# A change to a kernel

A Trainium2 kernel in raw Bass. Each change is traced through the code before it is run; then its result is given, and at the end why.

## The inputs

From the reference program:

~~~python
kernel_name = 'mk_vit_tower_d2_tok_img256_r4_6ba091'
~~~

The reference program's inputs, by name, type and shape:

~~~text
x: float32 [64, 3, 224, 224]
L0_tok_W: float32 [64, 768]
L0_tok_b: float32 [64]
L0_attn_Wq: float32 [512, 64]
L0_attn_Wk: float32 [64, 64]
L0_attn_Wv: float32 [64, 64]
L0_attn_Wo: float32 [64, 512]
L0_ffn_Wg: float32 [8, 64]
L0_ffn_bg: float32 [8]
L0_ffn_W1: float32 [8, 256, 64]
L0_ffn_b1: float32 [8, 256]
L0_ffn_W2: float32 [8, 64, 256]
L0_ffn_b2: float32 [8, 64]
L1_attn_ln1_g: float32 [64]
L1_attn_ln1_b: float32 [64]
L1_attn_Wx: float32 [64, 256]
L1_attn_bx: float32 [256]
L1_attn_Wq: float32 [32, 4]
L1_attn_Wk: float32 [32, 4]
L1_attn_Wv: float32 [32, 32]
L1_attn_Wo: float32 [256, 64]
L1_attn_bo: float32 [64]
L1_attn_ln2_g: float32 [64]
L1_attn_ln2_b: float32 [64]
L1_attn_W1: float32 [64, 256]
L1_attn_b1: float32 [256]
L1_attn_W2: float32 [256, 64]
L1_attn_b2: float32 [64]
L1_ffn_attention_mask: float32 [8, 1, 1, 1024]
L1_ffn_wr: float32 [64, 1]
L1_ffn_br: float32 [1]
L1_ffn_w1: float32 [64, 256]
L1_ffn_b1: float32 [256]
L1_ffn_w2: float32 [256, 64]
L1_ffn_b2: float32 [64]
~~~

## The kernel

This version passes the check below. Parts that the changes do not touch are left out, as marked.

~~~python
from contextlib import ExitStack
import numpy as np
import concourse.bass as bass
from concourse import mybir
F32 = mybir.dt.float32
F32R = mybir.dt.float32r
ALU = mybir.AluOpType
ACT = mybir.ActivationFunctionType
AX_X = mybir.AxisListType.X
C = 64
PATCH = 16
SIDE = 14
TOK = SIDE * SIDE
CH = TOK // 2
G = 4
PAIR = 2 * TOK
IMG_ROW = 64
HALF_PX = PATCH // 2
QUADS = 8
HEADS = 8
EXPERTS = 8
EP = EXPERTS // 2
HCH = 2 * EXPERTS
# ... lines 24 to 29 stand in the diff
DEPTH1 = 4
WO_AFTER = 2
DEPTH = 5
def at_least(eng, sem, value):
    if isinstance(value, int) and value <= 0:
        return
    eng.wait_ge(sem, value)
def wait_apart(eng, waits, sem, value):
    at_least(eng, sem, value)
    if not isinstance(value, int):
        eng.sem_inc(waits, 1)
class Links:
    def __init__(self, eng, sem, j, n):
        self.eng, self.sem, self.base, self.n, self.k = eng, sem, j * n, n, 0
    def mark(self, ins):
        self.k += 1
        ins.then_inc(self.sem, 1)
    def wait(self):
        self.eng.wait_ge(self.sem, self.base + self.k)
    def link(self, ins):
        self.mark(ins)
        self.wait()
# ... lines 52 to 56 left out
def vit_tower(nc, a, out):
    B = a["x"].shape[0]
    NP = B // 2
    with ExitStack() as ctx:
        def sb(name, shape, dt=F32):
            return ctx.enter_context(nc.sbuf_tensor(name, shape, dt))
        def sem(name):
            return ctx.enter_context(nc.semaphore(name))
        bank = [ctx.enter_context(nc.psum_tensor(f"bank{i}", [128, 512], F32)) for i in range(8)]
        v_dram = nc.dram_tensor("v_scratch", (NP, 2, C, TOK), F32, kind="Internal").ap()
        ctx_dram = nc.dram_tensor("ctx_scratch", (NP, 2, TOK, HEADS * C), F32, kind="Internal").ap()
        ident = sb("ident", [128, 128])
        ident2 = sb("ident2", [128, C])
        pick = sb("pick", [C, EP, 2, C])
        pick_r = sb("pick_r", [C, EP, 2 * C], F32R)
        tie_tok = sb("tie_tok", [CH, 2, TOK])
        tie_exp = sb("tie_exp", [CH, EXPERTS, EXPERTS])
        eps = sb("eps", [CH, G])
        half = sb("half", [CH, G])
# ... lines 76 to 79 left out
        wg_hi, wg_lo = sb("wg_hi", [128, EXPERTS], F32R), sb("wg_lo", [128, EXPERTS], F32R)
# ... lines 81 to 105 left out
        bg_b = sb("bg_b", [CH, EXPERTS])
# ... lines 107 to 109 left out
        wv_n, wg_n = sb("wv_n", [C, 2 * C]), sb("wg_n", [EXPERTS, 2 * C])
# ... lines 111 to 117 left out
        h_t = sb("h_t", [128, TOK])
# ... lines 119 to 125 left out
        v_lin = sb("v_lin", [128, TOK])
# ... lines 127 to 131 left out
        psum_ = [sb(f"psums{c}", [CH, HEADS]) for c in range(2)]
        rsum = [sb(f"rsum{c}", [CH, HEADS]) for c in range(2)]
        prob = [sb(f"prob{c}", [128, HEADS * TOK]) for c in range(2)]
        prob_t = [sb(f"prob_t{c}", [128, 2 * HEADS * CH]) for c in range(2)]
        ctx_sb = [sb(f"ctx_sb{c}", [CH, HEADS * C]) for c in range(2)]
        ctx_r = [sb(f"ctx_r{m}", [128, 4, TOK]) for m in range(2)]
        hid = sb("hid", [128, 2, 4, PAIR])
        x_px = hid[:, :, :, :].rearrange("p a b t -> p (a b t)").rearrange("p (m q t) -> p m q t", m=2, q=HALF_PX)
        w1_n = hid[:, :, :, :].rearrange("p a b t -> p (a b t)")[:, 0:HCH * 2 * C].rearrange("p (q c) -> p q c", q=HCH)
        w2_n = prob_t[1][:, 0:EP * 256].rearrange("p (q n) -> p q n", q=EP)
        wtok_n = prob[0][0:C, 0:3 * PATCH * PATCH]
        wq_n = prob[1][0:C, 0:2 * HEADS * C].rearrange("p (n c) -> p n c", n=HEADS)
# ... lines 144 to 150 stand in the diff
        gsum = sb("gsum", [CH, G])
        comb = sb("comb", [CH, G, EXPERTS])
        comb2 = sb("comb2", [CH, G, C])
        comb_t = sb("comb_t", [C, PAIR], F32R)
        comb_b = prob[0][:, :].rearrange("p (q t) -> p q t", q=EP)
        prod = prob[1][:, :].rearrange("p (q t) -> p q t", q=EP)
        x_m, x_l1, x_l2, x_l3 = (x_parts[:, k * PAIR:(k + 1) * PAIR] for k in range(4))
        turned = prob_t[0][0:CH, 0:3 * G * 2 * C].rearrange("p (k g d c) -> p k g d c", k=3, g=G, d=2)
        y_m, y_2, x4 = (turned[:, k] for k in range(3))
        tie_w = prob_t[1][0:CH, 0:G * TOK].rearrange("p (g t) -> p g t", g=G)
        w_b = prob_t[1][0:CH, G * TOK:G * TOK + PAIR]
        base3 = prob_t[1][0:CH, G * TOK + PAIR:G * TOK + PAIR + G * C].rearrange("p (g c) -> p g c", g=G)
        fx, h4, o_t, o_sb = (ctx_sb[k // 2][:, :].rearrange("p (k g c) -> p k g c", k=2, g=G)[:, k % 2] for k in range(4))
        hid2, hid3 = (ctx_r[m][:, :, :].rearrange("p (k m) t -> p k (m t)", k=2) for m in range(2))
        x3 = sb("x3", [CH, G, C])
        x3b = sb("x3b", [CH, G, C])
# ... lines 167 to 173 stand in the diff
        q_t = sb("q_t", [C, 2, CH])
        kx = sb("kx", [C + 1, 2, 32])
        m_t = sb("m_t", [C, 2, LH, LR])
        m_bd = sb("m_bd", [C, 2, C])
        base2 = sb("base2", [CH, G, C])
        w_i = sb("w_i", [CH, G])
        rank_w = sb("rank_w", [CH, G])
        w_sel = sb("w_sel", [CH, G])
        S = {}
        def sems(names):
            for n in names.split():
                S[n] = sem(n)
        sems("w_first w_loaded consts_ready zeroed setup_mm setup_done setup_link")
        for n in NORMS:
            sems(f"ln_{n} pow_{n}")
        sems("x_ld0 x_ld1 x_spread tok_ready tok_stored h0_ready h0_stored xt_ready xt_stored v_ready v_stored "
# ... lines 190 to 196 stand in the diff
        sems("l2_xt l2_hi l2_split l2_ff l2_gelu l2_out l2_h4 l2_base")
        sems("l3_xt l3_hi l3_split l3_w l3_wb l3_wi l3_wis l3_rank l3_ff l3_gelu l3_out l3_t l3_mul l3_fin l3_base "
             "l3_stored")
        v_ld = (S["v_ld0"], S["v_ld1"])
        x_ld = (S["x_ld0"], S["x_ld1"])
        ctx_wr, ctx_ld = (S["ctx_wr0"], S["ctx_wr1"]), (S["ctx_ld0"], S["ctx_ld1"])
        GATE_LINKS, KLINKS, QLINKS = 12, 3, 6
        SETUP = ["tok0", "tok1", "a0", "a1", "wv", "wo", "wg", "w1_0", "w1_1", "w1_2", "w1_3", "w2_0", "w2_1",
                 "wx", "bfull", "wqk", "qb", "kb", "vt", "u0", "u1", "u2", "u3", "b1m"]
        idx = {n: k for k, n in enumerate(SETUP)}
        def sbank(name):
            return bank[idx[name] % 8]
        def g_cols(g):
            c, m = g // 2, g % 2
            return slice(m * TOK + c * CH, m * TOK + (c + 1) * CH)
# ... lines 212 to 229 left out
        def weight_loads():
# ... lines 231 to 233 left out
            for k in range(2):
                w = slice(k * C, (k + 1) * C)
# ... lines 236 to 258 left out
            for i in range(4):
                r = slice(LD * i, LD * (i + 1))
# ... lines 261 to 276 left out
        def _(sp):
# ... lines 278 to 292 left out
            def read_ctx(j, m):
# ... lines 294 to 296 left out
                src = ctx_dram[j, m].rearrange("s n -> (s n)").rearrange("(k p t) -> p k t", k=4, t=TOK)
# ... lines 298 to 307 left out
                def at(lag, step, *args):
                    if live(lag):
                        step(i - lag, *args)
# ... lines 311 to 316 left out
                at(2, read_v, 1)
                at(2, read_v, 0)
                at(3, write_ctx, 2)
                at(3, write_ctx, 3)
                at(3, read_ctx, 0)
            run_lagged(sp, NP, DEPTH1, body1)
            for j in range(0, NP):
                sp.wait_ge(S["l3_fin"], j + 1)
                for c in range(2):
                    dst = out.rearrange("(j m) (c p) d -> j c p m d", m=2, c=2)[j, c]
                    sp.dma_start(dst, o_sb[:, 2 * c:2 * c + 2, :]).then_inc(S["l3_stored"], 16)
            sp.wait_ge(S["l3_stored"], 32 * NP)
# ... lines 329 to 335 stand in the diff
            nc.gpsimd.affine_select(out=ident[:], in_=ident[:], compare_op=ALU.not_equal, fill=1.0, base=0,
                                    pattern=[[-1, 128]], channel_multiplier=1).then_inc(S["consts_ready"], 1)
            nc.gpsimd.affine_select(out=tie_tok[:], in_=tie_tok[:], compare_op=ALU.is_gt, fill=0.0, base=0,
                                    pattern=[[CH, 2], [-1, TOK]], channel_multiplier=1).then_inc(S["consts_ready"], 1)
            nc.gpsimd.affine_select(out=tie_exp[:], in_=tie_exp[:], compare_op=ALU.is_gt, fill=0.0, base=0,
                                    pattern=[[1, 8], [-1, 8]], channel_multiplier=0).then_inc(S["consts_ready"], 1)
            for k, base in ((10, 0), (12, -C)):
                pool.wait_ge(S["consts_ready"], k)
                nc.gpsimd.affine_select(out=pick[:], in_=pick[:], compare_op=ALU.not_equal, fill=1.0,
                                        base=base // 2, pattern=[[-2, EP], [-1, 2], [0, C]],
                                        channel_multiplier=1).then_inc(S["consts_ready"], 1)
                nc.gpsimd.affine_select(out=ident2[:], in_=ident2[:], compare_op=ALU.not_equal, fill=1.0, base=base,
                                        pattern=[[-1, C]], channel_multiplier=1).then_inc(S["consts_ready"], 1)
            def rstd_pow(j, n):
                pool.wait_ge(S[f"ln_{n}"], LN[n] * j + 2)
                at_least(pool, S[f"pow_{n}"], POW[n] * j)
                nc.gpsimd.tensor_tensor(ve[n][:, :], mv[n][:, :, 1], eps[:, :], ALU.add).then_inc(S[f"pow_{n}"], 1)
                pool.wait_ge(S[f"pow_{n}"], POW[n] * j + 1)
                nc.gpsimd.tensor_tensor(rstd[n][:, :], ve[n][:, :], half[:, :], ALU.pow).then_inc(S[f"pow_{n}"], 1)
            def norm_apply(j, n):
                tt = nc.gpsimd.tensor_tensor
                scale = rstd[n][:, :].unsqueeze(2).to_broadcast([CH, G, C])
# ... lines 358 to 365 left out
                tt(dst[:, :, :], h[:, j], mv[n][:, :, 0:1].to_broadcast([CH, G, C]),
                   ALU.subtract).then_inc(S[f"pow_{n}"], 1)
                pool.wait_ge(S[f"pow_{n}"], POW[n] * j + 3)
                if n == "3":
                    tt(x3[:, :, :], x3[:, :, :], scale, ALU.mult).then_inc(S["ln_3"], 1)
                else:
                    at_least(pool, S["xm_t"], j)
                    for k in range(2):
                        tt(y_m[:, :, k, :], centred[:, :, :], scale, ALU.mult).then_inc(S["ln_m"], 1)
            def finish_pair(j):
# ... lines 376 to 378 left out
                nc.gpsimd.tensor_tensor(o_sb[:, :, :], o_t[:, :, :], base3[:, :, :], ALU.add).then_inc(S["l3_fin"], 1)
            pool.wait_ge(S["consts_ready"], 14)
            def spread_x(j, k):
                m, half = k // 2, k % 2
# ... lines 383 to 389 left out
                dst = x_px[IMG_ROW * half:IMG_ROW * (half + 1), m, :, :].rearrange("p q (r c) -> p r c q", r=SIDE)
                nc.gpsimd.tensor_copy(dst, src[:, :, :, HALF_PX * half:HALF_PX * (half + 1)])\
                    .then_inc(S["x_spread"], 1)
            def pow_a(j):
                pool.wait_ge(S["x_spread"], min(4 * j + 5, 4 * NP))
                rstd_pow(j, "a")
            def body1(i, live):
                def at(lag, step, *args):
                    if live(lag):
                        step(i - lag, *args)
                at(2, spread_x, 1)
                at(2, spread_x, 2)
                at(2, spread_x, 3)
                at(1, spread_x, 0)
# ... lines 404 to 417 stand in the diff
                    pool.wait_ge(S["prod_sum"], 3 * j + ep - 1)
                nc.gpsimd.tensor_tensor(prod[:, 0, :], prod[:, 0, :], prod[:, ep, :],
                                        ALU.add).then_inc(S["prod_sum"], 1)
            def base_mlp(j):
                pool.wait_ge(S["l1_fx"], j + 1)
                at_least(pool, S["l2_h4"], j)
                nc.gpsimd.tensor_tensor(base2[:, :, :], h[:, j], fx[:, :, :], ALU.add).then_inc(S["l2_base"], 1)
                pool.wait_ge(S["l2_base"], 2 * j + 1)
                nc.gpsimd.tensor_tensor(base2[:, :, :], base2[:, :, :],
                                        mb2_b[:, :].unsqueeze(1).to_broadcast([CH, G, C]),
                                        ALU.add).then_inc(S["l2_base"], 1)
            def base_ffn(j):
                pool.wait_ge(S["ln_6"], LN["6"] * (j + 1))
                at_least(pool, S["l3_fin"], j)
                nc.gpsimd.tensor_tensor(base3[:, :, :], x4[:, :, 0, :], h4[:, :, :], ALU.add).then_inc(S["l3_base"], 1)
            def base_attn(j):
                pool.wait_ge(S["ln_3"], LN["3"] * (j + 1))
                at_least(pool, S["l1_fx"], j)
                nc.gpsimd.tensor_tensor(x3b[:, :, :], x3[:, :, :],
                                        bo_b[:, :].unsqueeze(1).to_broadcast([CH, G, C]),
# ... lines 438 to 444 stand in the diff
            def body(i, live):
                def at(lag, step, *args):
                    if live(lag):
                        step(i - lag, *args)
                at(5, base_ffn)
                at(2, rstd_pow, "3")
                at(2, norm_apply, "3")
                at(4, rstd_pow, "6")
                at(2, rstd_pow, "4")
                at(3, rstd_pow, "5")
                at(0, rstd_pow, "m")
                at(3, base_mlp)
                at(0, norm_apply, "m")
                at(1, sum_experts, 1)
                at(2, base_attn)
                at(5, route)
# ... lines 461 to 467 stand in the diff
            pe.wait_ge(S["w_first"], 16 * N_FIRST)
            pe.wait_ge(S["consts_ready"], 14)
            def begin(name, *needs):
                at_least(pe, S["setup_done"], idx[name] - 7)
                for n in needs:
                    pe.wait_ge(S["setup_done"], idx[n] + 1)
            def done(ins):
                ins.then_inc(S["setup_mm"], 1)
            def mm(o, l, r, start=True, stop=True):
                return nc.tensor.matmul(o, l, r, start=start, stop=stop)
            def flat(t):
                return t[:, :, :, :].rearrange("p g k c -> p g (k c)")
            w_view = wtok_n.rearrange("e (k q) -> e q k", q=PATCH)
            for b in range(2):
                begin(f"tok{b}")
                o = sbank(f"tok{b}")[0:48, :].rearrange("p (q e) -> p q e", e=C)
                for q in range(8):
                    last = nc.tensor.transpose(o[:, q, :], w_view[:, 8 * b + q, :], ident[0:C, 0:C])
# ... lines 486 to 492 left out
            done(nc.tensor.transpose(sbank("wv")[:, 0:C], wv_n[:, :], ident[0:C, 0:C]))
            begin("wo")
            for k in range(4):
                last = nc.tensor.transpose(sbank("wo")[:, k * C:(k + 1) * C], wo_n[:, k * 128:(k + 1) * 128],
                                           ident[0:C, 0:C])
            done(last)
            begin("wg")
            done(nc.tensor.transpose(sbank("wg")[:, 0:EXPERTS], wg_n[:, :], ident[0:EXPERTS, 0:EXPERTS]))
            for b in range(4):
                begin(f"w1_{b}")
                for k in range(4):
                    last = nc.tensor.transpose(sbank(f"w1_{b}")[:, k * 128:(k + 1) * 128],
                                               w1_n[:, 4 * b + k, :], ident[:, :])
                done(last)
            for b in range(2):
                begin(f"w2_{b}")
                for k in range(4):
                    ep, hc = 2 * b + k // 2, k % 2
                    last = nc.tensor.transpose(sbank(f"w2_{b}")[:, k * 128:(k + 1) * 128],
                                               w2_n[:, ep, hc * 128:(hc + 1) * 128], ident[:, :])
# ... lines 513 to 515 left out
            for k in range(2):
                last = nc.tensor.transpose(sbank("wx")[:, k * C:(k + 1) * C], wx_n[:, k * 128:(k + 1) * 128],
                                           ident[0:C, 0:C])
# ... lines 519 to 530 left out
            for k in range(2):
                last = mm(sbank("qb")[0:CH, 0:32], wxa[:, k, C:C + 1].to_broadcast([128, CH]), bdq[:, k, :],
# ... lines 533 to 542 left out
            for i in range(4):
                begin(f"u{i}", "vt")
                r = slice(LD * i, LD * (i + 1))
# ... lines 546 to 556 left out
            def tok_part(j, q0, q1):
# ... lines 558 to 561 left out
                for q in range(q0, q1):
                    for m in range(2):
                        last = mm(bank[0][m * C:(m + 1) * C, 0:TOK], w_tok[:, q, :], x_px[:, m, q, :],
# ... lines 565 to 567 left out
            def h0_turn(j):
                pe.wait_ge(S["tok_stored"], j + 1)
                for c in range(2):
                    last = nc.tensor.transpose(bank[0][0:CH, 256 + c * 128:256 + (c + 1) * 128],
                                               h_t[:, c * CH:(c + 1) * CH], ident[:, :])
                last.then_inc(S["h0_ready"], 1)
            def turn_norm(y, o, ln, j, ready):
                pe.wait_ge(S[ln], LN[ln[3:]] * (j + 1))
                for g in range(G):
                    last = nc.tensor.transpose(o[:, g_cols(g)], y[:, g, 0:2 * C], ident[0:CH, 0:CH])
                last.then_inc(S[ready], 1)
            def v_mm(j):
                pe.wait_ge(S["xt_stored"], j + 1)
                for m in range(2):
                    r = slice(m * C, (m + 1) * C)
                    last = mm(bank[0][r, 0:TOK], wv_t[r, :], x_a[j % 2][r, m * TOK:(m + 1) * TOK])
                last.then_inc(S["v_ready"], 1)
            def g_mm(j, k):
                pe.wait_ge(S["xt_stored"], j + 1)
                free_slot(pe, "g", j, k)
                for odd, b in enumerate(slot_banks("g", j, k)):
                    r = slice(odd * C, (odd + 1) * C)
                    mm(bank[b][:, 0:PAIR], a_w[r, k, :], x_a[j % 2][r, :]).then_inc(S["g_ready"], 1)
            def scores(j, q):
# ... lines 592 to 596 left out
                for i in range(2):
                    for odd in range(2):
                        r = slice(odd * C, (odd + 1) * C)
                        last = mm(bank[banks[odd]][0:CH, i * TOK:(i + 1) * TOK],
                                  g_sb[j % 2][r, 2 * hh + i, m * TOK + c * CH:m * TOK + (c + 1) * CH],
                                  x_a[j % 2][r, m * TOK:(m + 1) * TOK])
# ... lines 603 to 605 left out
            def turn_probs(j, u, k):
# ... lines 607 to 612 left out
                for q in range(4):
                    last = nc.tensor.transpose(bank[PT_BANK[t % 2]][0:CH, q * CH:(q + 1) * CH],
                                               p[:, 4 * hh + q, tc * CH:(tc + 1) * CH], ident[0:CH, 0:CH])
# ... lines 616 to 628 left out
            def turn_ctx(j, u):
                pe.wait_ge(S["pv_kept"], 4 * j + u + 1)
                for q in range(4):
                    last = nc.tensor.transpose(bank[7][0:CH, q * 128:(q + 1) * 128], ctx_t[:, q * CH:(q + 1) * CH],
                                               ident[:, :])
# ... lines 634 to 649 left out
                def at(lag, step, *args):
                    if live(lag):
                        step(i - lag, *args)
# ... lines 653 to 698 left out
            def gate_mm(j):
                pe.wait_ge(S["xm_split"], j + 1)
                for g in range(G):
                    o = bank[4][0:CH, PAIR + g * EXPERTS:PAIR + (g + 1) * EXPERTS]
                    mm(o, x_m[:, g_cols(g)], wg_hi[:, :], start=True, stop=False)
                    last = mm(o, x_m[:, g_cols(g)], wg_lo[:, :], start=False, stop=True)
                last.then_inc(S["gate_ready"], 1)
            def turn_gate(j):
                wait_apart(pe, S["pe_waits"], S["gate_link"], GATE_LINKS * (j + 1))
                for g in range(G):
                    last = nc.tensor.transpose(bank[4][0:C, g_cols(g)], comb2[:, g, :], ident[0:CH, 0:CH])
                last.then_inc(S["comb_ready"], 1)
            def spread_gate(j, ep):
                if ep == 0:
                    pe.wait_ge(S["comb_stored"], j + 1)
                else:
                    pe.wait_ge(S["cb_stored"], EP * j + ep)
                mm(bank[4][:, 0:PAIR], pick_r[:, ep, :], comb_t[:, :]).then_inc(S["cb_ready"], 1)
            def ff1(j, u):
                for q in (2 * u, 2 * u + 1):
                    if q == 0:
                        pe.wait_ge(S["xm_split"], j + 1)
                    at_least(pe, S["relu_done"], HCH * j + q - 1)
                    mm2(bank[q % 2][:, 0:PAIR], w1_hi[:, q, :], w1_lo[:, q, :], x_m[:, :]).then_inc(S["ff1_ready"], 1)
# ... lines 723 to 732 left out
            def moe_out(j):
                pe.wait_ge(S["prod_sum"], 3 * j + 3)
                for g in range(G):
                    last = mm(bank[2][0:CH, g * C:(g + 1) * C], prod[:, 0, g_cols(g)], ident2[:, :])
                last.then_inc(S["moe_ready"], 1)
            def l1_k(j):
                pe.wait_ge(S["l1_split"], j + 1)
                mm2(bank[5][0:32, 0:PAIR], wqk_hi[:, 32:64], wqk_lo[:, 32:64], x_l1[:, :]).then_inc(S["l1_k"], 1)
            def l1_q(j):
                pe.wait_ge(S["l1_kb"], j + 1)
                for g in range(G):
                    o = bank[5][0:CH, g * 32:(g + 1) * 32]
                    mm(o, x_l1[:, g_cols(g)], wqk_hi[:, 0:32], start=True, stop=False)
# ... lines 746 to 752 stand in the diff
                                               kl[:, m, c * CH:(c + 1) * CH], ident[0:32, 0:32])
                last.then_inc(S["l1_kt"], 1)
            def l1_g(j):
                pe.wait_ge(S["l1_kts"], j + 1)
                for m in range(2):
                    for c in range(2):
                        last = mm(bank[5][0:C + 1, 256 + m * 32:256 + (m + 1) * 32], n3[:, 2 * c + m, C:2 * C + 1],
                                  k_t[:, 2 * c + m, :], start=(c == 0), stop=(c == 1))
                last.then_inc(S["l1_g"], 1)
            def l1_qt(j):
                pe.wait_ge(S["l1_gs"], j + 1)
                wait_apart(pe, S["pe_waits"], S["l1_qlink"], QLINKS * (j + 1))
                q = ql[:, :, :].rearrange("p (c n) r -> p c (n r)", c=2)
                for c in range(2):
                    last = nc.tensor.transpose(bank[5][0:C, c * CH:(c + 1) * CH], q[:, c, :], ident[0:CH, 0:CH])
# ... lines 768 to 772 left out
            def l1_mt(j):
                wait_apart(pe, S["pe_waits"], S["l1_ms"], j + 1)
                nc.tensor.transpose(bank[5][0:C, 384:384 + C], m_t[:, :, :, :].rearrange("p m n r -> p (m n r)"),
                                    ident[0:C, 0:C]).then_inc(S["l1_mt"], 1)
            def l1_attn(j):
                pe.wait_ge(S["l1_mts"], 2 * (j + 1))
                pe.wait_ge(S["l1_qts"], j + 1)
                for c in range(2):
                    last = mm(bank[5][0:CH, c * 128:(c + 1) * 128], q_t[:, c, :],
                              m_bd[:, :, :].rearrange("p m o -> p (m o)"))
# ... lines 783 to 800 left out
            def l3_wi(j):
                wait_apart(pe, S["pe_waits"], S["l3_wb"], j + 1)
                for g in range(G):
                    last = nc.tensor.transpose(bank[7][0:CH, 400 + g:401 + g], w_b[0:1, g_cols(g)], ident[0:1, 0:1])
                last.then_inc(S["l3_wi"], 1)
            def turn_xm(j):
                at_least(pe, S["cb_stored"], EP * j)
                turn_norm(flat(y_m), bank[4], "ln_m", j, "xm_t")
# ... lines 809 to 829 left out
                def at(lag, step, *args):
                    if live(lag):
                        step(i - lag, *args)
# ... lines 833 to 873 left out
        def _(act):
# ... lines 875 to 883 left out
            def exps(j, u, k):
# ... lines 885 to 890 left out
                for i in range(2):
                    n = 4 * (k // 2) + 2 * i + k % 2
                    last = nc.scalar.activation(prob[c][0:CH, n * TOK:(n + 1) * TOK],
                                                bank[b][0:CH, i * TOK:(i + 1) * TOK], ACT.Exp,
# ... lines 895 to 910 left out
            def store_tok(j):
                act.wait_ge(S["tok_ready"], j + 1)
                at_least(act, S["h0_ready"], j)
                nc.scalar.activation(h_t[:, :], bank[0][:, 0:TOK], ACT.Identity,
# ... lines 915 to 918 left out
                def at(lag, step, *args):
                    if live(lag):
                        step(i - lag, *args)
# ... lines 922 to 952 left out
            def relu(j, q):
                ep = q // 4
                act.wait_ge(S["ff1_ready"], HCH * j + q + 1)
# ... lines 956 to 959 left out
            def store_comb(j):
                act.wait_ge(S["comb_ready"], j + 1)
                at_least(act, S["cb_ready"], EP * j)
                nc.scalar.activation(comb_t[:, :], bank[4][0:C, 0:PAIR], ACT.Copy).then_inc(S["comb_stored"], 1)
            def store_gate(j, ep):
                act.wait_ge(S["cb_ready"], EP * j + ep + 1)
                at_least(act, S["prod_done"], EP * (j - 1) + ep + 1)
                nc.scalar.activation(comb_b[:, ep, :], bank[4][:, 0:PAIR], ACT.Copy).then_inc(S["cb_stored"], 1)
            def k_bias_add(j):
                act.wait_ge(S["l1_k"], j + 1)
                at_least(act, S["l1_kt"], j)
                nc.scalar.activation(kl[:, :, :], bank[5][0:32, 0:PAIR].rearrange("p (m t) -> p m t", m=2),
                                     ACT.Identity, bias=k_bias[:, :]).then_inc(S["l1_kb"], 1)
            def k_exp(j):
                act.wait_ge(S["l1_klink"], KLINKS * j + 1)
                for m in range(2):
                    last = nc.scalar.activation(kl[:, m, :], kl[:, m, :], ACT.Exp, bias=kmax[:, m:m + 1],
                                                accum_out=ksum[:, m:m + 1])
                last.then_inc(S["l1_kexp"], 1)
            def q_exp(j):
                act.wait_ge(S["l1_qlink"], QLINKS * j + 3)
                nc.scalar.activation(ql[:, :, :], ql[:, :, :], ACT.Exp).then_inc(S["l1_qexp"], 1)
            def gate_exp(j):
                act.wait_ge(S["gate_link"], GATE_LINKS * j + 3)
# ... lines 984 to 990 stand in the diff
                act.wait_ge(S[ff], 2 * j + k + 1)
                if k == 0:
                    at_least(act, S[out_sem], j)
                nc.scalar.activation(hid_t[:, k, :], bank[b][:, 0:PAIR], func,
                                     bias=bias[:, k:k + 1]).then_inc(S[done], 1)
            def l2_gelu(j, k):
                gelu(j, k, 6, "l2_ff", "l2_gelu", hid2, m1_bias, ACT.Gelu, "l2_out")
            def l3_gelu(j, k):
                gelu(j, k, 7, "l3_ff", "l3_gelu", hid3, fb1_c, ACT.Gelu_apprx_tanh, "l3_out")
            def hi_xm(j):
                hi_part(j, x_m, 4, "xm_t", "xm_hi", "ff1_ready", HCH * j)
# ... lines 1002 to 1007 left out
            def body2(i, live):
                def at(lag, step, *args):
                    if live(lag):
                        step(i - lag, *args)
# ... lines 1012 to 1029 left out
                at(0, gate_exp)
# ... lines 1031 to 1047 left out
        def _(dve):
            V = nc.vector
            def tt(o, x, y, op):
                return V.tensor_tensor(o, x, y, op)
# ... lines 1052 to 1054 left out
            for t in (w_tok[:], bdq[:], bdk[:], bdv[:], m_bd[:]):
                zero.mark(V.memset(t, 0.0))
            zero.mark(V.memset(comb2[:], 0.0))
            zero.mark(V.memset(n3[:, :, 2 * C:2 * C + 1], 1.0))
            zero.mark(V.memset(g1_aug[C:C + 1, :], 1.0))
            zero.wait()
            dve.wait_ge(S["consts_ready"], 14)
            zero.mark(V.tensor_copy(pick_r[:, :, :], pick[:, :, :, :].rearrange("p q r d -> p q (r d)")))
# ... lines 1063 to 1067 left out
            def split(hi, lo, src, scalar):
                zero.link(V.tensor_scalar(hi, src, scalar, None, ALU.mult))
                return V.scalar_tensor_tensor(out=lo, in0=src, scalar=scalar, in1=hi.bitcast(F32), op0=ALU.mult,
                                              op1=ALU.subtract)
# ... lines 1072 to 1075 left out
            scale = float(np.float32(1.0) / np.sqrt(HEADS).astype(np.float32))
            for b in range(2):
                start(f"a{b}")
                for r in range(2):
                    p = slice(r * C, (r + 1) * C)
                    own = sbank(f"a{b}")[p, 256 * r:256 * (r + 1)].rearrange("p (n c) -> p n c", n=2)[:, :, 0:C]
                    last = V.tensor_scalar(a_w[p, b, :].rearrange("p (n c) -> p n c", n=2), own, scale, None, ALU.mult)
                    if r == 0:
                        zero.mark(last)
# ... lines 1085 to 1091 left out
            finish(split(wg_hi[:, :], wg_lo[:, :], sbank("wg")[:, 0:EXPERTS], 1.0))
            for b in range(4):
                start(f"w1_{b}")
                w = slice(4 * b, 4 * b + 4)
# ... lines 1096 to 1102 left out
            for i in range(4):
                r = slice(LD * i, LD * (i + 1))
                for k in range(2):
                    n = 4 * k + i
                    zero.mark(V.tensor_copy(bdq[r, k, n * LR:(n + 1) * LR], q1_n[r, :]))
                    zero.mark(V.tensor_copy(bdk[r, k, n * LR:(n + 1) * LR], k1_n[r, :]))
                zero.mark(V.tensor_copy(bdv[r, r], v1_n[r, :]))
            zero.wait()
            start("wx")
            wx_t = sbank("wx")[:, 0:2 * C].rearrange("p (k c) -> p k c", k=2)
            zero.mark(V.tensor_copy(wx_dup[:, :, 0:C], wx_t))
            zero.mark(V.tensor_copy(wx_dup[:, :, C:2 * C], wx_t))
            finish(V.tensor_copy(wxa[:, :, 0:C], wx_t))
            start("bfull")
            finish(tt(wxa[:, :, C], sbank("bfull")[:, 0:2], bx_c[:, :], ALU.add))
# ... lines 1118 to 1125 left out
            for i in range(4):
                start(f"u{i}")
                finish(V.tensor_scalar(u_w[:, i::4, :],
                                       sbank(f"u{i}")[0:C + 1, 0:2 * C].rearrange("p (k o) -> p k o", k=2),
                                       g1_aug[:, 0:1], None, ALU.mult))
            start("b1m")
            zero.mark(tt(m1_bias[:, :], sbank("b1m")[:, 0:2], mb1_c[:, :], ALU.add))
            split_m = split(m1_hi[:, :], m1_lo[:, :], m1_n[:, :], g2_dup[:, 0:1])
            zero.mark(split_m)
            zero.mark(split(f1_hi[:, :], f1_lo[:, :], f1_n[:, :], 1.0))
            zero.link(V.tensor_copy(wr_hi[:, :], wr_n[:, 0:1].to_broadcast([128, CH])))
            finish(tt(wr_lo[:, :], wr_n[:, 0:1].to_broadcast([128, CH]), wr_hi[:, :].bitcast(F32), ALU.subtract))
            zero.wait()
            V.engine_nop().then_inc(S["setup_done"], 1)
            def ln_stats(n, j, src, ready, ready_at):
# ... lines 1141 to 1146 left out
                L.mark(last)
# ... lines 1148 to 1150 left out
                L.mark(last)
            def ln_apply(n, j, src, dst, free=None, free_at=0):
# ... lines 1153 to 1155 left out
                for g in range(G):
                    o, x = dst(g), src(g)
                    if len(o.shape) == 3:
                        x = x.unsqueeze(1).to_broadcast([CH, 2, C])
                    last = V.tensor_scalar(o, x, mv[n][:, g, 0:1], rstd[n][:, g:g + 1], ALU.subtract, ALU.mult)
                last.then_inc(S[f"ln_{n}"], 1)
            def lo_part(j, dst, b, hi, split_sem):
                dve.wait_ge(S[hi], j + 1)
                tt(dst[C:128, :], bank[b][C:128, 0:PAIR], dst[C:128, :].bitcast(F32),
                   ALU.subtract).then_inc(S[split_sem], 1)
# ... lines 1166 to 1182 left out
            def invert_sums(j, u):
# ... lines 1184 to 1186 left out
                V.reciprocal(rsum[c][:, :], psum_[c][:, :]).then_inc(S["recip_done"], 1)
            def normalise(j, u):
# ... lines 1189 to 1192 left out
                tt(ctx_sb[c][:, :].rearrange("p (h q d) -> p h q d", h=2, q=4),
                   bank[7][0:CH, :].rearrange("p (q h d) -> p h q d", h=2, q=4),
                   rsum[c][:, :].rearrange("p (h q) -> p h q", h=2).unsqueeze(3).to_broadcast([CH, 2, 4, C]),
                   ALU.mult).then_inc(S["ctx_norm"], 1)
# ... lines 1197 to 1200 left out
            def store_v(j):
                dve.wait_ge(S["v_ready"], j + 1)
                at_least(dve, S["v_written"], 16 * j)
                V.tensor_copy(v_lin[:, :], bank[0][:, 0:TOK]).then_inc(S["v_stored"], 1)
            def add_attention(j):
                dve.wait_ge(S["wo_ready"], j + 1)
                dve.wait_ge(S["h0_stored"], j + 1)
                tt(h[:, j], bank[0][0:CH, 0:256].rearrange("p (g c) -> p g c", g=G), h[:, j],
                   ALU.add).then_inc(S["wo_added"], 1)
# ... lines 1210 to 1218 left out
                def at(lag, step, *args):
                    if live(lag):
                        step(i - lag, *args)
# ... lines 1222 to 1263 left out
            def weigh(j, ep):
                dve.wait_ge(S["ff2_ready"], EP * j + ep + 1)
                dve.wait_ge(S["cb_stored"], EP * j + ep + 1)
                if ep == 0:
                    at_least(dve, S["moe_ready"], j)
                V.scalar_tensor_tensor(out=prod[:, ep, :], in0=bank[2 + ep % 2][:, 0:PAIR], scalar=b2_c[:, ep:ep + 1],
                                       in1=comb_b[:, ep, :], op0=ALU.add, op1=ALU.mult).then_inc(S["prod_done"], 1)
            def gate_scores(j):
                L = Links(dve, S["gate_link"], j, GATE_LINKS)
                dve.wait_ge(S["gate_ready"], j + 1)
                L.link(tt(gs[:, :, :], bank[4][0:CH, PAIR:PAIR + 32].rearrange("p (g e) -> p g e", g=G),
                          bg_b[:, :].unsqueeze(1).to_broadcast([CH, G, EXPERTS]), ALU.add))
                L.link(V.tensor_reduce(gmax[:, :], gs[:, :, :], AX_X, ALU.max, negate=True))
# ... lines 1277 to 1288 stand in the diff
                                              op0=ALU.is_lt, op1=ALU.mult))
                L.link(V.tensor_reduce(gsum[:, :], gexp[:, :, :], AX_X, ALU.add))
                L.link(V.reciprocal(gmax[:, :], gsum[:, :]))
                L.link(tt(comb[:, :, :], gexp[:, :, :], gmax[:, :].unsqueeze(2).to_broadcast([CH, G, EXPERTS]),
                          ALU.mult))
                at_least(dve, S["comb_ready"], j)
                L.link(V.tensor_copy(comb2[:, :, 0:EXPERTS].bitcast(F32R), comb[:, :, :]))
                L.mark(tt(comb2[:, :, 32:32 + EXPERTS], comb[:, :, :], comb2[:, :, 0:EXPERTS], ALU.subtract))
                L.end()
            def add_experts(j):
                dve.wait_ge(S["moe_ready"], j + 1)
                tt(h[:, j], bank[2][0:CH, 0:256].rearrange("p (g c) -> p g c", g=G), h[:, j],
                   ALU.add).then_inc(S["moe_added"], 1)
            def k_max(j):
                dve.wait_ge(S["l1_kb"], j + 1)
# ... lines 1304 to 1313 stand in the diff
                dve.wait_ge(S["l1_q"], j + 1)
                at_least(dve, S["l1_m"], j)
                L.link(tt(qv, bank[5][0:CH, 0:128].rearrange("p (g n) -> p g n", g=G),
                          q_bias[:, :].unsqueeze(1).to_broadcast([CH, G, 32]), ALU.add))
                L.link(V.tensor_reduce(qmax[:, :], ql[:, :, :], AX_X, ALU.max, negate=True))
                L.link(tt(ql[:, :, :], ql[:, :, :], qmax[:, :].unsqueeze(2).to_broadcast([CH, G * LH, LR]), ALU.add))
            def q_norm(j):
                L = Links(dve, S["l1_qlink"], j, QLINKS)
                L.k = 3
                dve.wait_ge(S["l1_qexp"], j + 1)
                L.link(V.tensor_reduce(qmax[:, :], ql[:, :, :], AX_X, ALU.add))
                L.link(V.reciprocal(qmax[:, :], qmax[:, :]))
                L.mark(tt(ql[:, :, :], ql[:, :, :], qmax[:, :].unsqueeze(2).to_broadcast([CH, G * LH, LR]), ALU.mult))
                L.end()
            def store(j, dst, src, ready, done, free=None):
                dve.wait_ge(S[ready], j + 1)
                if free:
                    at_least(dve, S[free], j)
                V.tensor_copy(dst, src).then_inc(S[done], 1)
# ... lines 1333 to 1356 stand in the diff
            def tokens(b):
                return bank[b][0:CH, 0:256].rearrange("p (g c) -> p g c", g=G)
            def store_k_t(j):
                store(j, k_t[:, :, :], bank[5][0:CH, 128:256].rearrange("p (g n) -> p g n", g=G), "l1_kt", "l1_kts",
                      "l1_g")
            def store_kx(j):
                store(j, kx[:, :, :], bank[5][0:C + 1, 256:320].rearrange("p (m n) -> p m n", m=2), "l1_g", "l1_gs",
                      "l1_m")
            def store_qm(j):
                store(j, q_t[:, :, :], bank[5][0:C, 0:TOK].rearrange("p (c t) -> p c t", c=2), "l1_m", "l1_qts",
                      "l1_attn")
                store(j, m_t[:, :, :, :].rearrange("p m n r -> p n m r"),
                      bank[5][0:C, 320:384].rearrange("p (n m r) -> p n m r", n=LH, m=2), "l1_m", "l1_ms", "l1_mt")
            def store_w_i(j):
                store(j, w_i[:, :], bank[7][0:CH, 400:404], "l3_wi", "l3_wis")
            def add_fx(j):
# ... lines 1373 to 1376 left out
                tt(fx[:, :, :], tokens(5), x3b[:, :, :], ALU.add).then_inc(S["l1_fx"], 1)
            def add_h4(j):
# ... lines 1379 to 1381 left out
                tt(h4[:, :, :], tokens(6), base2[:, :, :], ALU.add).then_inc(S["l2_h4"], 1)
            def add_b2(j):
                dve.wait_ge(S["l3_out"], j + 1)
                at_least(dve, S["l3_fin"], j)
                tt(o_t[:, :, :], tokens(7), fb2_b[:, :].unsqueeze(1).to_broadcast([CH, G, C]),
                   ALU.add).then_inc(S["l3_t"], 1)
# ... lines 1388 to 1406 left out
            def lo_xm(j):
                lo_part(j, x_m, 4, "xm_hi", "xm_split")
# ... lines 1409 to 1414 left out
            def body2(i, live):
                def at(lag, step, *args):
                    if live(lag):
                        step(i - lag, *args)
# ... lines 1419 to 1425 left out
                at(1, gate_scores)
                at(0, norm_stats, "m")
                at(3, store_kx)
                at(2, add_experts)
                at(5, store_w_i)
                at(2, norm_stats, "3")
                at(1, gate_weights)
                at(4, add_h4)
                at(3, store_qm)
                at(4, norm_stats, "6")
                at(3, store_m)
# ... lines 1437 to 1449 stand in the diff
                at(5, add_b2)
                at(3, lo_l2)
            run_lagged(dve, NP, DEPTH, body2)
_INS = ["x", "L0_tok_W", "L0_tok_b", "L0_attn_Wq", "L0_attn_Wk", "L0_attn_Wv", "L0_attn_Wo", "L0_ffn_Wg", "L0_ffn_bg",
        "L0_ffn_W1", "L0_ffn_b1", "L0_ffn_W2", "L0_ffn_b2", "L1_attn_ln1_g", "L1_attn_ln1_b", "L1_attn_Wx",
        "L1_attn_bx", "L1_attn_Wq", "L1_attn_Wk", "L1_attn_Wv", "L1_attn_Wo", "L1_attn_bo", "L1_attn_ln2_g",
        "L1_attn_ln2_b", "L1_attn_W1", "L1_attn_b1", "L1_attn_W2", "L1_attn_b2", "L1_ffn_attention_mask", "L1_ffn_wr",
        "L1_ffn_br", "L1_ffn_w1", "L1_ffn_b1", "L1_ffn_w2", "L1_ffn_b2"]
_UNUSED = {"L1_ffn_attention_mask"}
def kernel(**inputs):
    import numpy as _np
# ... lines 1461 to 1471 left out
    shape = (inputs["x"].shape[0], TOK, C)
# ... lines 1473 to 1476 left out
~~~

## The check

Each version is built for the chip and then run in the instruction-level simulator with its race detector on. The run must end, and the outputs must be finite and agree with the reference within bounds. A version can fail by a data race, a semaphore race, a deadlock, NaN or inf, wrong values, a read of memory that it has not written, or a refusal by the build. The simulator fills memory that was never written with NaN and refuses most reads of bytes that still belong to an earlier tile.

## Change 1, to the kernel above

~~~diff
--- before.py
+++ after.py
@@ -24,6 +24,7 @@
 LH, LR, LD = 8, 4, 32
 KEEP = TOK // 2 - 1
 EPS = 1e-5
+TIE = -float(np.finfo(np.float32).tiny)
 POOL_NORMS = "m3"
 LN = {"a": 3, "m": 4, "3": 3, "4": 3, "5": 3, "6": 3}
 POW = {n: 3 if n in POOL_NORMS else 2 for n in LN}
@@ -144,7 +145,6 @@
         wo_n = prob_t[0][0:C, 0:512]
         gs = sb("gs", [CH, G, EXPERTS])
         above = sb("above", [CH, G, EXPERTS, EXPERTS])
-        tied = sb("tied", [CH, G, EXPERTS, EXPERTS])
         rank_e = sb("rank_e", [CH, G, EXPERTS])
         gmax = sb("gmax", [CH, G])
         gexp = sb("gexp", [CH, G, EXPERTS])
@@ -167,7 +167,7 @@
         centred = sb("centred", [CH, G, C])
         n3 = sb("n3", [CH, G, 2 * C + 1])
         kl = sb("kl", [32, 2, TOK])
-        kmax, ksum, krec = sb("kmax", [32, 2]), sb("ksum", [32, 2]), sb("krec", [32, 2])
+        kmax, ksum, krec = sb("kmax", [32, 2]), sb("ksum", [32, 2]), sb("krec", [64, 1])
         k_t = sb("k_t", [CH, G, 32])
         ql = sb("ql", [CH, G * LH, LR])
         qmax = sb("qmax", [CH, G * LH])
@@ -190,7 +190,7 @@
              "v_written v_ld0 v_ld1 g_ready g_kept scores_ready max_ready exp_done pt_ready pt_dve pt_act "
              "pv_ready pv_kept back_ready ctx_norm ctx_wr0 ctx_wr1 ctx_ld0 ctx_ld1 wo_ready wo_added recip_done")
         sems("sp_waits pe_waits dve_waits")
-        sems("xm_t xm_hi xm_split gate_ready gate_link gate_rank gate_exp comb_ready comb_stored cb_ready cb_stored ff1_ready "
+        sems("xm_t xm_hi xm_split gate_ready gate_link gate_exp comb_ready comb_stored cb_ready cb_stored ff1_ready "
              "relu_done ff2_ready prod_done prod_sum moe_ready moe_added")
         sems("l1_xt l1_hi l1_split l1_k l1_kb l1_klink l1_kexp l1_kt l1_kts l1_q l1_qlink l1_qexp "
              "l1_qts l1_g l1_gs l1_m l1_ms l1_mt l1_mts l1_attn l1_fx l1_x3b l1_zero")
@@ -329,7 +329,7 @@
         @block.gpsimd
         def _(pool):
             k = 0
-            for t, v in ((ident, 0.0), (ident2, 0.0), (tie_tok, 1.0), (tie_exp, 1.0), (half, -0.5), (eps, EPS), (pick, 0.0)):
+            for t, v in ((ident, 0.0), (ident2, 0.0), (tie_tok, TIE), (tie_exp, TIE), (half, -0.5), (eps, EPS), (pick, 0.0)):
                 nc.gpsimd.memset(t[:], v).then_inc(S["consts_ready"], 1)
                 k += 1
             pool.wait_ge(S["consts_ready"], k)
@@ -404,14 +404,6 @@
                 at(2, pow_a)
             pool.wait_ge(S["setup_done"], idx["w1_3"] + 1)
             run_lagged(pool, NP, DEPTH1, body1)
-            def gate_ranks(j):
-                pool.wait_ge(S["gate_link"], GATE_LINKS * j + 5)
-                nc.gpsimd.tensor_tensor(tied[:, :, :, :], tied[:, :, :, :],
-                                        tie_exp[:, :, :].unsqueeze(1).to_broadcast([CH, G, EXPERTS, EXPERTS]),
-                                        ALU.mult).then_inc(S["gate_rank"], 1)
-                pool.wait_ge(S["gate_rank"], 2 * j + 1)
-                nc.gpsimd.tensor_tensor(above[:, :, :, :], above[:, :, :, :], tied[:, :, :, :],
-                                        ALU.add).then_inc(S["gate_rank"], 1)
             def sum_experts(j, ep):
                 pool.wait_ge(S["prod_done"], EP * j + ep + 1)
                 if ep > 1:
@@ -438,7 +430,7 @@
                                         ALU.add).then_inc(S["l1_x3b"], 1)
             def route(j):
                 pool.wait_ge(S["l3_t"], j + 1)
-                pool.wait_ge(S["l3_rank"], 9 * j + 9)
+                pool.wait_ge(S["l3_rank"], 5 * j + 5)
                 nc.gpsimd.tensor_tensor(o_t[:, :, :], o_t[:, :, :],
                                         w_sel[:, :].unsqueeze(2).to_broadcast([CH, G, C]),
                                         ALU.mult).then_inc(S["l3_mul"], 1)
@@ -461,7 +453,6 @@
                 at(5, finish_pair)
                 at(1, sum_experts, 2)
                 at(1, sum_experts, 3)
-                at(0, gate_ranks)
             run_lagged(pool, NP, DEPTH, body)
         @block.tensor
         def _(pe):
@@ -746,7 +737,7 @@
                     last = mm(o, x_l1[:, g_cols(g)], wqk_lo[:, 0:32], start=False, stop=True)
                 last.then_inc(S["l1_q"], 1)
             def l1_kt(j):
-                wait_apart(pe, S["pe_waits"], S["l1_klink"], KLINKS * (j + 1))
+                pe.wait_ge(S["l1_kexp"], j + 1)
                 for g in range(G):
                     c, m = g // 2, g % 2
                     last = nc.tensor.transpose(bank[5][0:CH, 128 + g * 32:128 + (g + 1) * 32],
@@ -984,7 +975,7 @@
                 nc.scalar.activation(gexp[:, :, :], gexp[:, :, :], ACT.Exp).then_inc(S["gate_exp"], 1)
             def router_bias(j):
                 act.wait_ge(S["l3_w"], j + 1)
-                at_least(act, S["l3_rank"], 9 * j)
+                at_least(act, S["l3_rank"], 5 * j)
                 nc.scalar.activation(w_b[:, :], bank[7][0:CH, 0:PAIR], ACT.Identity,
                                      bias=br_b[:, :]).then_inc(S["l3_wb"], 1)
             def gelu(j, k, b, ff, done, hid_t, bias, func, out_sem):
@@ -1277,12 +1268,13 @@
                 L.mark(tt(gexp[:, :, :], gs[:, :, :], gmax[:, :].unsqueeze(2).to_broadcast([CH, G, EXPERTS]), ALU.add))
                 other = gs[:, :, :].unsqueeze(2).to_broadcast([CH, G, EXPERTS, EXPERTS])
                 own = gs[:, :, :].unsqueeze(3).to_broadcast([CH, G, EXPERTS, EXPERTS])
-                L.mark(tt(above[:, :, :, :], other, own, ALU.is_gt))
-                L.mark(tt(tied[:, :, :, :], other, own, ALU.is_equal))
+                L.link(tt(above[:, :, :, :], other, own, ALU.subtract))
+                L.mark(tt(above[:, :, :, :], above[:, :, :, :],
+                          tie_exp[:, :, :].unsqueeze(1).to_broadcast([CH, G, EXPERTS, EXPERTS]), ALU.is_gt))
             def gate_weights(j):
                 L = Links(dve, S["gate_link"], j, GATE_LINKS)
                 L.k = 5
-                dve.wait_ge(S["gate_rank"], 2 * j + 2)
+                L.wait()
                 L.link(V.tensor_reduce(rank_e[:, :, :], above[:, :, :, :], AX_X, ALU.add))
                 dve.wait_ge(S["gate_exp"], j + 1)
                 L.link(V.scalar_tensor_tensor(out=gexp[:, :, :], in0=rank_e[:, :, :], scalar=1.5, in1=gexp[:, :, :],
@@ -1304,10 +1296,8 @@
                 V.tensor_reduce(kmax[:, :], kl[:, :, :], AX_X, ALU.max, negate=True).then_inc(S["l1_klink"], 1)
             def k_norm(j):
                 dve.wait_ge(S["l1_kexp"], j + 1)
-                V.reciprocal(krec[:, :], ksum[:, :]).then_inc(S["l1_klink"], 1)
-                dve.wait_ge(S["l1_klink"], KLINKS * j + 2)
-                tt(kl[:, :, :], kl[:, :, :], krec[:, :].unsqueeze(2).to_broadcast([32, 2, TOK]),
-                   ALU.mult).then_inc(S["l1_klink"], 1)
+                for m in range(2):
+                    V.reciprocal(krec[32 * m:32 * m + 32, :], ksum[:, m:m + 1]).then_inc(S["l1_klink"], 1)
             qv = ql[:, :, :].rearrange("p (g n) r -> p g (n r)", g=G)
             def q_shift(j):
                 L = Links(dve, S["l1_qlink"], j, QLINKS)
@@ -1333,24 +1323,20 @@
             def store_m(j):
                 dve.wait_ge(S["l1_mt"], j + 1)
                 at_least(dve, S["l1_attn"], j)
+                dve.wait_ge(S["l1_klink"], KLINKS * (j + 1))
                 for m in range(2):
-                    V.tensor_copy(m_bd[32 * m:32 * m + 32, m, :],
-                                  bank[5][32 * m:32 * m + 32, 384:384 + C]).then_inc(S["l1_mts"], 1)
-            def rank_ties(j):
+                    r = slice(32 * m, 32 * m + 32)
+                    V.tensor_scalar(m_bd[r, m, :], bank[5][r, 384:384 + C], krec[r, 0:1], None,
+                                    ALU.mult).then_inc(S["l1_mts"], 1)
+            def rank_tokens(j):
                 dve.wait_ge(S["l3_wis"], j + 1)
                 for g in range(G):
                     c, m = g // 2, g % 2
                     V.scalar_tensor_tensor(out=tie_w[:, g, :], in0=w_b[:, m * TOK:(m + 1) * TOK], scalar=w_i[:, g:g + 1],
-                                           in1=tie_tok[:, c, :], op0=ALU.is_equal, op1=ALU.mult)\
-                        .then_inc(S["l3_rank"], 1)
-            def rank_tokens(j):
-                for g in range(G):
-                    c, m = g // 2, g % 2
-                    dve.wait_ge(S["l3_rank"], 9 * j + g + 1)
-                    V.scalar_tensor_tensor(out=tie_w[:, g, :], in0=w_b[:, m * TOK:(m + 1) * TOK], scalar=w_i[:, g:g + 1],
-                                           in1=tie_w[:, g, :], op0=ALU.is_gt, op1=ALU.add,
+                                           in1=tie_tok[:, c, :], op0=ALU.subtract, op1=ALU.is_gt,
                                            accum_out=rank_w[:, g:g + 1]).then_inc(S["l3_rank"], 1)
-                dve.wait_ge(S["l3_rank"], 9 * j + 8)
+            def select_tokens(j):
+                dve.wait_ge(S["l3_rank"], 5 * j + 4)
                 at_least(dve, S["l3_mul"], j)
                 V.scalar_tensor_tensor(out=w_sel[:, :], in0=rank_w[:, :], scalar=KEEP - 0.5, in1=w_i[:, :],
                                        op0=ALU.is_lt, op1=ALU.mult).then_inc(S["l3_rank"], 1)
@@ -1437,13 +1423,13 @@
                 at(2, norm_stats, "4")
                 at(3, add_fx)
                 at(3, norm_stats, "5")
-                at(5, rank_ties)
+                at(5, rank_tokens)
                 at(2, norm_apply, "4")
                 at(3, norm_apply, "5")
                 at(1, weigh, 0)
                 at(2, lo_l1)
                 at(1, weigh, 1)
-                at(5, rank_tokens)
+                at(5, select_tokens)
                 at(2, k_max)
                 at(4, norm_apply, "6")
                 at(2, q_shift)
~~~

### Trace

1. Hunks, in order.
- `TIE` = -1.17549435e-38, the smallest normal fp32, negated.
- `tied` is dropped.
- `krec` goes from [32,2] to [64,1].
- Semaphore `gate_rank` is dropped.
- Pool memsets of `tie_tok` and `tie_exp` change from 1.0 to `TIE`.
- Pool step `gate_ranks` is removed, as is its call.
- `route` waits for `5*j+5`, and `router_bias` for `5*j`.
- PE `l1_kt` waits for `l1_kexp` in place of `l1_klink`.
- `gate_scores` and `gate_weights` do subtract, then `is_gt` against `tie_exp`, all on DVE.
- `k_norm` makes two reciprocals into `krec`, and `kl` stays unnormalised.
- `store_m` multiplies bank 5 rows by `krec`.
- The token rank takes one pass with `accum_out`. The selection becomes `select_tokens`, and the body calls are renamed.

2. Does the threshold give the same rank as "greater, or equal with a lower index"? `tie_exp` has pattern `[[1, 8], [-1, 8]]`, so the value is own - other. Where own > other, `TIE` is kept; elsewhere it is 0.
- own 3, other 1, tie: 0 > -tiny gives 1.
- own 1, other 3, tie: 0 > 0 gives 0.
- A real negative difference between scores of ordinary size is far below -tiny, so it gives 0. A positive one gives 1.

The first axis is own (`unsqueeze(3)`) and the last is other (`unsqueeze(2)`), which agrees. `tie_tok` uses p + 98c - t > 0, with own token = p + 98c. The new `in0 - scalar` is `w_b - w_i`, other minus own, so the sign is right. `TIE` is normal, so subnormal treatment does not affect it.

3. Who writes `tie_exp` before DVE reads it? Pool does. There are 7 memsets, 3 selects and 4 selects from the loop, 14 increments in all. DVE has `dve.wait_ge(S["consts_ready"], 14)` during setup, which closes the moved read.

4. Gate counts, 12 per pair. `gate_scores` has gs 1, gmax 2, gexp 3, subtract 4 (a link, so waited on) and compare 5. For j=0 ACT waits for 3, for j=1 it waits for 15, and gexp is still the third increment. `gate_weights` sets `L.k = 5`, and `L.wait()` asks 12j+5: 5, then 17, then 29. The links are rank_e 6, gexp 7, gsum 8, reciprocal 9, comb 10, comb2 11 and the last mark 12, so `GATE_LINKS` still holds. The in-place compare follows a completion wait, as the Trainium skill's VectorE page requires for a same-engine read after write. The next pair's `above` write comes after the linked reduce. The operands are fp32 SBUF starting at partition 0, with three free dims at most.

5. Does the removed Pool step take away an ordering that Pool relied on? Its waits were `gate_link` and its own `gate_rank`. `rstd_pow` and `norm_apply` wait on `ln_*`, `pow_*` and `xm_t`. `sum_experts` waits for `prod_done` and `prod_sum`, `base_mlp` for `l1_fx` and `l2_h4`, and `base_attn` for `ln_3` and `l1_fx`. The printed Pool steps carry their own waits. No printed `gate_rank` wait remains.

6. Token ranks, 5 per pair. For j=0 `rank_tokens` brings 1 to 4, `select_tokens` waits for 4 and adds the fifth, and `route` waits for 5. For j=1 the counts are 6 to 9, a wait for 9, then 10. For the last pair the final value is 5NP. May `rank_tokens(j+1)` overwrite `rank_w` while `select_tokens(j)` reads it? `l3_wis` for j+1 follows `l3_wi`, which follows `l3_wb`, and `router_bias(j+1)` waits for `l3_rank` 5(j+1). That chain includes the selection. It also protects `w_b`, `w_i` and `tie_w`.

7. Is `accum_out` a sum when op1 is `is_gt`? In the old line op1 was `add`, so the old code does not separate a fixed sum from a reduction by op1. The VectorE page describes an accumulator read as a second step, but the Trainium skill does not say which operator this form uses. A fixed sum gives the count of ones, 0 to 195, compared with KEEP - 0.5. This stays as a residual risk of wrong values.

8. Moving the k normalisation. Row (n,r) of `kl` for image m scales column (m,n,r) of `kx`, including row C from the ones column. Lines 768 to 772 are left out, but the stored shape `p (n m r)` and the `u_w` layout fit a product per head, linear in those columns. The transpose puts m, n, r on row 32m+4n+r. `krec[32m+nr]` = 1/`ksum[nr,m]` matches that row. Exponentials are at most 1 and each sum is at least about 1, so the range is safe.

9. Operands. The reciprocal reads partitions 0-31 and, for m=1, writes 32-63. The held-instruction model in the VectorE page treats start quadrants of input and output separately, and 32 rows fit one quadrant. In `store_m` in0 is PSUM, the scalar is SBUF on the same 32 rows and the output is fp32 SBUF, which is one PSUM input.

10. `l1_klink` has 3 per pair: `k_max` 1, reciprocals 2 and 3. `store_m` waits for 3(j+1), so both halves of `krec` have landed. `k_exp(j+1)` waits for 3(j+1)+1, after both reads of `ksum`. May `krec` be overwritten early? `k_norm(j+1)` waits for `l1_kexp`, which follows `k_max(j+1)`, and `store_m(j)` stands before that `k_max` in the body. `kl` is rewritten only after `l1_kt` reaches j. No new wait forms a cycle in the printed lines.

11. Bank 5: the old `l1_kt` wait came after `k_norm` on DVE, and so probably after `q_shift(j)`, which reads `bank[5][0:CH, 0:128]`. The new wait follows `k_exp`, which needs only `k_max(j)`, and `k_max` is issued before `q_shift`. `l1_kt` writes columns 128:256 of the same bank and quadrants, which the PSUM page calls a collision if simultaneous. What could still order them is ACT running `q_exp(j)` before `k_exp(j)`, or an intervening PE wait on a later DVE result. The PE and ACT bodies are left out, so this is neither closed nor shown.

12. Dropping `wait_apart` there removes no `pe_waits` increment, since the value is an int; no printed line waits on that semaphore. SBUF use falls.

13. Weighing: ranks, counts and algebra hold. The riskiest new access is the `l1_kt` write to bank 5 beside the `q_shift` read, and only unseen issue order can close it. For the other new read, `krec` in `store_m`, the closing line is `dve.wait_ge(S["l1_klink"], KLINKS * (j + 1))`. The forecast is a pass, with a bank 5 race as the main alternative and wrong values from the accumulator second.

Verdict before the run: it passes the check (chance of passing: 69 in 100).

### Result

The version failed with a data race.

~~~text
PsumBankConflict: PSUM bank conflict (core 0): PE WRITE(bank5) and the earlier DVE READ(bank5) both use PSUM bank 5, partitions 0-31, and nothing orders them: the earlier instruction is DVE instruction #1784 and engine PE is only synchronized with DVE instructions through #1783.
Prior Instruction I-28099 : DVE TensorTensor wait:S[l1_q]>=1 out=[dt.float32@ql_set:[[128, 98], [1, 128]]] in=[dt.float32@bank5_set:[[512, 98], [1, 128]], dt.float32@q_bias_set:[[32, 98], [0, 4], [1, 32]]] op=AluOpType.add  update:S[l1_qlink]++1
Current Instruction I-12087 :  PE Matmult wait:S[l1_kexp]>=1 out=[dt.float32@bank5_set+128:[[512, 98], [1, 32]]] in=[dt.float32@ident_set:[[128, 32], [1, 32]], dt.float32@kl_set:[[392, 32], [1, 98]]] start_tensor_calc=True stop_tensor_calc=True is_transpose=True tile_size=(32, 128) tile_position=(0, 0) 
~~~

## Trying a fix

Step 11 found it: DVE #1784 is the first `tt` of `q_shift(0)`, and I-12087 is `l1_kt(0)`. Its `l1_kexp` wait covers DVE only through #1783. A repair must count that read's own increment, `l1_qlink` 6j+1, before the transposes.

~~~diff
--- before.py
+++ after.py
@@ -739,4 +739,5 @@
             def l1_kt(j):
                 pe.wait_ge(S["l1_kexp"], j + 1)
+                wait_apart(pe, S["pe_waits"], S["l1_qlink"], QLINKS * j + 1)
                 for g in range(G):
                     c, m = g // 2, g % 2
~~~

The first increment per pair marks completion of the bank 5 read, and `L.link` orders the later ones after it. The DVE body issues `k_max`, `norm_apply` and `q_shift` with no `k_norm` between, so the old wait already came after this read and no cycle arises. No count changes. What remains is a value fault the race hid, chiefly `accum_out` with `is_gt`. A pass is likelier. Chance of passing: 76 in 100.

The patched version passed the check.

The run confirms that the added `l1_qlink` wait cures the race and that the race hid no second fault from this check; the patched version was not run on a chip. "No count changes" holds here: only where the value is no int does `wait_apart` also add an increment of `pe_waits`. "A repair must count that read's own increment" is too strict: a wait on a later DVE increment, such as the old `l1_klink` count, also comes after the read. Any overlap of `l1_kt` with that `q_shift` read is given up. The move of the k normalisation stays.

## Why change 1 failed

The deciding rule is in the message and in the Trainium skill's PSUM page: two engines on one bank and 32-partition quadrant at the same time collide even at disjoint columns, raising an error and mostly giving the reader wrong data. A chip would meet this fault whenever the two accesses overlap; that was not run.

Before the change, the `l1_klink` count of `KLINKS * (j + 1)` protected these lines, because `k_norm` stood behind the read on DVE.

The trace in hindsight. Step 11 named the exact pair and the wait whose removal exposed it. The error is in the weighing. Step 13 says "only unseen issue order can close it" and still forecasts a pass, so an order that no printed line gives was in effect assumed.

The printed chain `k_max`, `k_exp`, `l1_kexp`, `l1_kt` stops at `k_max` on DVE, which the printed body places before `q_shift`. The replacement wait names no increment of `l1_qlink`, and the first printed PE wait on it is in `l1_qt`, which needs `l1_gs` and so comes after `l1_kt`. That should have made the race the leading forecast.

Step 11's "probably after `q_shift(j)`" could also be settled: `k_norm(j)` needs `k_max(j)`, and the printed lines put only `norm_apply` between `k_max` and `q_shift`.

The doubt in step 7 about `accum_out` with `ALU.is_gt` concerns lines that the patched version keeps, so it was no fault in this check. The recounts in steps 4, 6 and 10 (12, 5 and 3 increments per pair) hold.

To carry over. When a wait on another engine's late increment is replaced by one on an earlier increment, list every access by that engine to the same PSUM bank and quadrant that the old count may have covered, disjoint columns included, and require for each an order that the code shows, directly or through other waits.
